# A change to a kernel

A Trainium2 kernel in raw Bass. Each change is traced through the code before it is run; then its result is given, and at the end why.

## The inputs

The reference program's inputs, by name, type and shape:

~~~text
x: float32 [3125, 64]
src: int32 [103125]
dst: int32 [103125]
edge_type_500: int32 [103125]
edge_type_8: int32 [103125]
edge_weight: float32 [103125]
L0_gnn_edge_W: float32 [3, 129, 64]
L0_gnn_edge_b: float32 [3, 64]
L0_gnn_node_W: float32 [3, 128, 64]
L0_gnn_node_b: float32 [3, 64]
L1_gnn_W_enc: float32 [64, 64]
L1_gnn_b_enc: float32 [64]
L1_gnn_W_rel: float32 [8, 64, 64]
L1_gnn_W_self: float32 [64, 64]
L1_gnn_bias: float32 [64]
L2_gnn_W1l: float32 [64, 64]
L2_gnn_b1: float32 [64]
L2_gnn_W1r: float32 [64, 64]
L2_gnn_W2l: float32 [64, 64]
L2_gnn_b2: float32 [64]
L2_gnn_W2r: float32 [64, 64]
L3_gnn_relation_embed: float32 [500, 64]
L3_gnn_ln_gamma: float32 [2, 64]
L3_gnn_ln_beta: float32 [2, 64]
L3_gnn_W_h: float32 [2, 64, 128]
L3_gnn_W_t: float32 [2, 64, 128]
L3_gnn_W_r: float32 [2, 64, 128]
L3_gnn_att_h: float32 [2, 2, 64]
L3_gnn_att_t: float32 [2, 2, 64]
L3_gnn_att_r: float32 [2, 2, 64]
L3_gnn_W_o: float32 [2, 128, 64]
~~~

## The kernel

This version passes the check below. Parts that the changes do not touch are left out, as marked.

~~~python
import numpy as np
import concourse.bass as bass
from concourse import mybir
from contextlib import ExitStack
FP32, BF16, FP16 = mybir.dt.float32, mybir.dt.bfloat16, mybir.dt.float16
I32, I16, U32 = mybir.dt.int32, mybir.dt.int16, mybir.dt.uint32
ALU = mybir.AluOpType
ACT = mybir.ActivationFunctionType
AX = mybir.AxisListType
ds = bass.ds
P = 128
D = 64
NODES = 3125
EDGES = 103125
BLK = -(-NODES // P)
ROWS = -(-EDGES // P)
RTILES = -(-ROWS // P)
TAIL = EDGES - (ROWS - 1) * P
GRP = 13
STEPS = ROWS // GRP
QUARTERS = 375
CHUNKS = 4 * QUARTERS
assert CHUNKS >= (EDGES + BLK * BLK * (P - 1)) // P + 3 * BLK and GRP * STEPS == ROWS
KT = -(-CHUNKS // P)
NONE = 255
BIG = 3.0e38
# ... lines 27 to 35 stand in the diff
        self.h, self.at = handle, 0
def after(eng, sem, value, apart=False):
    if not isinstance(value, int):
        eng.wait_ge(sem.h, value)
        if apart or eng.engine == mybir.EngineType.Pool:
            eng.nop(nofuse=True)
    elif value > 0:
        eng.wait_ge(sem.h, value)
class Program:
    def __init__(self, nc, ctx, ins, out):
        self.nc, self.ctx, self.ins, self.out = nc, ctx, ins, out
        self.sems = {}
        self.names = {}
    def sb(self, name, shape, dt, ctx=None):
        self.names[name] = n = self.names.get(name, 0) + 1
        return (ctx or self.ctx).enter_context(self.nc.sbuf_tensor(f"{name}_{n}", shape, dt))
    def ps(self, name, shape, ctx, dt=FP32):
# ... lines 53 to 62 left out
def chain(eng, sem, ops):
    for op in ops:
        op().then_inc(sem.h, 1)
        sem.at += 1
        eng.wait_ge(sem.h, sem.at)
def constants(p):
# ... lines 69 to 74 left out
    p.upper = p.sb("upper", [P, P], FP32)
    p.ones = p.sb("ones", [P, P], FP32)
    p.onesb = p.sb("onesb", [P, 2], BF16)
    made, ready = p.sem("iotas"), p.sem("dve")
    with p.block() as block:
        @block.gpsimd
        def _(eng):
            eng.iota(p.row[:], [[1, P]], base=0, channel_multiplier=0,
                     allow_small_or_imprecise_dtypes=True).then_inc(made.h, 1)
            eng.iota(p.col[:], [[P, 8]], base=0, channel_multiplier=1,
                     allow_small_or_imprecise_dtypes=True).then_inc(made.h, 1)
            made.at += 2
        @block.vector
        def _(eng):
            eng.wait_ge(made.h, 2)
# ... lines 90 to 100 left out
def load_edges(p, s):
    nc, ins = p.nc, p.ins
    ctx = ExitStack()
    with ctx:
        raw = p.sb("raw", [P, 4, RTILES, P], I32, ctx)
        part = p.sb("part", [P, 6, RTILES, P], I32, ctx)
# ... lines 107 to 113 left out
        full = RTILES - 1
        last = ROWS - 1 - full * P
        with p.block() as block:
            @block.gpsimd
            def _(eng):
                eng.memset(raw[:, 0:2, full, :], 31 * P).then_inc(filled.h, 1)
                eng.memset(raw[:, 2:4, full, :], 0).then_inc(filled.h, 1)
                eng.memset(frow[:, 3, full, :], 0.0).then_inc(filled.h, 1)
                filled.at += 3
            @block.sync
            def _(eng):
                eng.wait_ge(filled.h, f0 + 3)
                for i, a in enumerate(srcs + [ins["edge_weight"]]):
# ... lines 127 to 131 left out
                    eng.dma_start(to[last:last + 1, full, 0:TAIL],
                                  a[(ROWS - 1) * P:EDGES].unsqueeze(0)).then_inc(loaded.h, 16)
# ... lines 134 to 175 left out
            def _(eng):
                for i in range(7):
                    for j in range(RTILES):
# ... lines 179 to 183 left out
                        eng.copy(to, turned[:, n % 2, 0:k]).then_inc(got.h, 1)
# ... lines 185 to 189 left out
def count_buckets(p, s):
    nc = p.nc
    ctx = ExitStack()
    with ctx:
# ... lines 194 to 198 left out
        with p.block() as block:
            @block.vector
            def _(eng):
                eng.memset(s.before[:, 0, :], 0.0)
                def step(g, h):
                    after(eng, pe, p0 + g - 1 if not (isinstance(g, int) and g < 2) else 0)
                    one_hot_columns(eng, so[:, h], s.edge_cols[:, 0, ds(g * GRP, GRP)], p).then_inc(v.h, 1)
                    one_hot_columns(eng, do_[:, h], s.edge_cols[:, 1, ds(g * GRP, GRP)], p).then_inc(v.h, 1)
# ... lines 207 to 213 left out
                for b in range(BLK):
                    h = s.before[:, 1:ROWS + 1, b]
                    eng.tensor_tensor_scan(h, s.ones_row[:], h, 0.0, ALU.mult, ALU.add).then_inc(v.h, 1)
# ... lines 217 to 219 left out
            def _(eng):
                def step(g, h):
                    after(eng, v, v0 + 2 * g + 2)
                    after(eng, act, a0 + g - 1 if not (isinstance(g, int) and g < 2) else 0)
                    for c in range(GRP):
                        mm = eng.matmul(counts[h][0:BLK, c * BLK:(c + 1) * BLK], so[:, h, c, :],
                                        do_[:, h, c, :], start=True, stop=True)
                    mm.then_inc(pe.h, 1)
# ... lines 228 to 246 left out
    ctx = ExitStack()
# ... lines 248 to 263 left out
        v, pe, ld, pool = p.sem("dve"), p.sem("pe"), p.sem("loaded"), p.sem("pool")
# ... lines 265 to 335 left out
def relation_scores(p, s):
    nc, ins = p.nc, p.ins
    ctx = ExitStack()
    W = HEADS * D
    with ctx:
# ... lines 341 to 348 left out
        v, pe, ld, act = p.sem("dve"), p.sem("pe"), p.sem("loaded"), p.sem("act")
        v0, p0, l0, a0 = v.at, pe.at, ld.at, act.at
        last = RELS_BIG - (RB - 1) * P
        with p.block() as block:
# ... lines 353 to 365 left out
            def _(eng):
                eng.wait_ge(ld.h, l0 + 64)
                for j in range(RB):
                    mm = eng.transpose(ps[:, j * P:(j + 1) * P], rel[:, j, :], p.ident[:])
                mm.then_inc(pe.h, 1)
                eng.wait_ge(v.h, v0 + 2)
                for j in range(RB):
                    for l in range(LAYERS):
                        mm = eng.matmul(po[:, j, l * W:(l + 1) * W], relT[0:D, j, :], wr[:, l, :],
                                        start=True, stop=True)
                mm.then_inc(pe.h, 1)
# ... lines 377 to 405 left out
def sort_edges(p, s):
    nc = p.nc
    ctx = ExitStack()
    GE = GRP * P
    with ctx:
# ... lines 411 to 432 left out
        hot, lookd, ready = p.sem("sort_hot"), p.sem("sort_found"), p.sem("sort_ready")
# ... lines 434 to 436 left out
        L, S = p.sem("dve_sort"), STEPS
        with p.block() as block:
# ... lines 439 to 460 left out
            def _(eng):
# ... lines 462 to 469 left out
                def step(g, h, first):
# ... lines 471 to 480 left out
                    one_hot_columns(eng, dox[:, h], s.edge_cols[:, 1, ds(g * GRP, GRP)], p).then_inc(hot.h, 1)
# ... lines 482 to 500 left out
                    eng.tensor_reduce(recs[:, h, :, 4:8],
                                      relg[h][:, 0:GRP * 12].rearrange("p (c i r) -> p c r i", i=3, r=4),
                                      AX.X, ALU.add).then_inc(ready.h, 1)
                body(eng, step)
            @block.tensor
            def _(eng):
                def step(g, h, first):
# ... lines 508 to 510 left out
                    for c in range(GRP):
# ... lines 512 to 514 left out
                        for t in range(RB):
                            mm = eng.matmul(relg[h][:, c * 12:(c + 1) * 12], tyT[:, h, t, c * P:(c + 1) * P],
                                            s.rel_parts[:, t].rearrange("p i r -> p (i r)"),
                                            start=(t == 0), stop=(t == RB - 1))
                    mm.then_inc(lookd.h, 1)
# ... lines 520 to 529 left out
                body(eng, step)
                for h in range(2):
                    eng.wait_ge(sent[h].h, 16 * GRP * S // 2)
def load_sorted(p, s):
    nc = p.nc
    ctx = ExitStack()
    with ctx:
        mixed = p.sb("mixed", [P, CHUNKS], FP32, ctx)
        rows = p.sb("rows", [P, 3, KT, P], FP16, ctx)
        parts = p.sb("ew_parts", [P, 3, CHUNKS], FP32, ctx)
# ... lines 540 to 545 stand in the diff
        with p.block() as block:
            @block.sync
            def _(eng):
                eng.dma_start(s.e[:].rearrange("p k r -> p (k r)"),
                              s.sorted_d[0:P * CHUNKS, :].rearrange("(p k) r -> p (k r)", p=P)
                              ).then_inc(ld.h, 16)
                for i in range(2):
                    eng.dma_start(blocks[:, i], s.blocks_d[i, 0:CHUNKS].partition_broadcast(P)).then_inc(ld.h, 16)
                eng.wait_ge(act.h, a0 + 3 * KT)
                full = KT - 1
                for i in range(3):
                    to = s.pos_rows[i]
                    eng.dma_start(to[0:full * P * P].rearrange("(j p e) -> p j e", p=P, e=P),
                                  rows[:, i, 0:full, :]).then_inc(ld.h, 16)
                    n = CHUNKS - full * P
                    eng.dma_start(to[full * P * P:CHUNKS * P].rearrange("(p e) -> p e", e=P),
                                  rows[0:n, i, full, :]).then_inc(ld.h, 16)
                eng.wait_ge(act.h, a0 + 6 * KT)
# ... lines 564 to 572 stand in the diff
            def _(eng):
                eng.wait_ge(ld.h, l0 + 48)
                chain(eng, v, [lambda: eng.scalar_tensor_tensor(
                    mixed[:], s.e[:, :, 2], float(P), s.e[:, :, 0], ALU.mult, ALU.add)])
                chain(eng, v, [
                    lambda: eng.tensor_copy(near[:], s.e[:, :, 3]),
                    lambda: eng.tensor_copy(parts[:, 0], near[:]),
                    lambda: eng.tensor_tensor(parts[:, 2], s.e[:, :, 3], near[:], ALU.subtract),
                    lambda: eng.tensor_copy(near[:], parts[:, 2]),
                    lambda: eng.tensor_copy(parts[:, 1], near[:]),
# ... lines 583 to 595 stand in the diff
            def _(eng):
                eng.wait_ge(v.h, v0 + 7)
                for i in range(6):
                    for j in range(KT):
                        n = i * KT + j
                        k = min(P, CHUNKS - j * P)
                        of = (parts[:, i - 3, j * P:j * P + k] if i > 2 else mixed[:, j * P:j * P + k] if i == 2
                              else s.e[:, j * P:j * P + k, i])
                        after(eng, act, a0 + n - 1 if n >= 2 else 0)
                        eng.transpose(ps[0:k, n % 2, 0:P], of, p.ident[:]).then_inc(pe.h, 1)
                        pe.at += 1
            @block.scalar
            def _(eng):
                for i in range(6):
                    for j in range(KT):
                        n = i * KT + j
                        k = min(P, CHUNKS - j * P)
# ... lines 613 to 616 left out
GB = 5
def linear(p, s, of, K, layers, setup=None):
    nc = p.nc
    ctx = ExitStack()
    with ctx:
# ... lines 622 to 627 left out
        G, NL = BLK // GB, len(layers)
        NO = len(op)
        with p.block() as block:
            @block.gpsimd
            def _(eng):
                def step(g):
                    if not isinstance(g, int):
                        after(eng, pe, g + p0)
                    eng.tensor_copy(held[:], of[:, ds(g * GB, GB), :]).then_inc(pool.h, 1)
# ... lines 637 to 641 left out
            def _(eng):
                with eng.Fori(0, G) as g:
                    after(eng, pool, g + (q0 + 1))
                    for b in range(GB):
                        mm = eng.transpose(tp[:, b * P:(b + 1) * P], held[:, b, :], p.ident[:])
                    mm.then_inc(pe.h, 1)
                    after(eng, v, g + (v0 + 1))
                    for n, (w, bias, N, func, out) in enumerate(layers):
                        if n >= NO:
                            after(eng, act, g * NL + (a0 + n - NO + 1))
                        for b in range(GB):
                            mm = eng.matmul(op[n % NO][:, b * N:(b + 1) * N], turned[0:K, b * P:(b + 1) * P],
                                            w, start=True, stop=bias is None)
                            if bias is not None:
                                mm = eng.matmul(op[n % NO][:, b * N:(b + 1) * N], p.ones[0:1, :], bias,
                                                start=False, stop=True)
                        mm.then_inc(mm_done.h, 1)
# ... lines 659 to 676 left out
def fetch(p, pairs):
    ld = p.sem("loaded")
    with p.block() as block:
        @block.sync
        def _(eng):
            for to, of in pairs:
                eng.dma_start(to, of).then_inc(ld.h, 16)
                ld.at += 16
            eng.wait_ge(ld.h, ld.at)
def on_vector(p, ops):
    v = p.sem("dve")
    with p.block() as block:
        @block.vector
        def _(eng):
            chain(eng, v, [lambda op=op: op(eng) for op in ops])
def split_stage(p, x, parts):
    on_vector(p, [
        lambda e: e.tensor_copy(parts[0], x),
        lambda e: e.tensor_tensor(x, x, parts[0], ALU.subtract),
        lambda e: e.tensor_copy(parts[1], x),
        lambda e: e.tensor_tensor(parts[2], x, parts[1], ALU.subtract)])
def layernorm(p, x, out, tmp, gamma=None, beta=None):
    ctx = ExitStack()
# ... lines 700 to 737 left out
def load_words(p, eng, table, t, count):
    of = p.ctl[32 * table:32 * table + 1, ds(t * CTL, count * CTL)]
    _, words = p.nc.values_load_multi_w_load_instructions(
        of, [eng.engine], min_val=0, max_val=WORD,
        skip_runtime_bounds_check_because="the table is computed here from block numbers that are clamped to 0..24")
    return words
def dst_at(words, q, most):
    return (words[0] % LOW if q == 0 else words[q]).with_bounds(min_val=0, max_val=most)
def src_at(words, most):
    return (words[0] >> 16).with_bounds(min_val=0, max_val=most)
def edge_pass(p, s, rows, cols, field, hot_dt, table, banks, hot_parts, gather, scatter, G_shape,
              vector=None, scalar=None, finish=None, pool=None, free_when_made=False, H=2, turn_dt=BF16, extra=None):
    nc = p.nc
    ctx = ExitStack()
    NR, NH = len(rows), len(hot_parts)
    ND = NR + (1 if extra else 0)
    with ctx:
        idx = p.sb("idx", [P, 4, NR, 4 * P], FP16, ctx)
        hotT = p.sb("hotT", [P, 2, NH, 4 * P], turn_dt, ctx)
        hot = p.sb("hot", [P, 2, 4, P], hot_dt, ctx)
# ... lines 758 to 760 left out
        if banks:
            acc = p.ps("acc", [P, banks * 512], ctx)
        G = G_shape(ctx)
        idx_in = [p.sem(f"positions_{c}") for c in range(4)]
        turned, hots = p.sem("gather_hot"), p.sem("scatter_hot")
        gathered, taken, made, scattered = (p.sem(x) for x in ("gathered", "taken", "made", "scattered"))
# ... lines 767 to 776 left out
        def scatter_positions(eng, t, c, field):
            eng.tensor_copy(place[:, c % 2].unsqueeze(2), s.e[:, ds(t * 4, 4), field:field + 1]).then_inc(placed.h, 1)
            later(eng, placed, pl0, t + 1)
        env = dict(scatter_positions=scatter_positions, placed=placed, place=place, idx=idx, hotT=hotT, hot=hot, acc=acc if banks else None, G=G, later=later,
                   gathered=gathered, taken=taken, made=made, scattered=scattered, hots=hots,
                   g0=g0, t0=t0, m0=m0, sc0=sc0, h0=h0)
        with p.block() as block:
            @block.sync
            def _(eng):
                def step(t, c):
# ... lines 787 to 791 left out
                    if extra:
                        if not isinstance(t, int) or t >= 4:
                            later(eng, gathered, g0, t * H - 3 * H)
                        eng.dma_start(extra[0][0:EW, c], extra[1][:, ds(t * (4 * P), 4 * P)]).then_inc(idx_in[c].h, 16)
# ... lines 796 to 851 left out
            def _(eng):
                for b in range(banks):
                    eng.matmul(acc[:, b * 512:(b + 1) * 512], s.zeros[:, 0:P], s.zeros[:], start=True, stop=True,
                               skip_group_check=True)
                def step(t, c, held, gathers=True, scatters=True):
# ... lines 857 to 865 left out
                    for h in range(H):
                        if gathers:
                            later(eng, made if free_when_made else taken, m0 if free_when_made else t0,
                                  t * H + h - H + 1)
                            gather(eng, c, h, at, env).then_inc(gathered.h, 1)
                        if scatters:
                            later(eng, made, m0, t * H + h - H + 1)
                            scatter(eng, c, h, was, env).then_inc(scattered.h, 1)
# ... lines 874 to 877 left out
                with eng.Fori(1, Q // 4) as i:
                    held = None
                    for c in range(4):
                        held = step(i * 4 + c, c, held, scatters=scatter is not None)
                held = None
                for t in range(Q // 4 * 4, Q):
                    held = step(t, t % 4, held, scatters=scatter is not None)
                if scatter is not None:
                    step(Q, Q % 4, held, gathers=False)
                    scattered.at += pairs
                gathered.at += pairs
        placed.at += Q
        if not free_when_made:
            taken.at += pairs
        if scatter is not None:
            made.at += pairs
def gnn_layer(p, s, l, degrees):
# ... lines 895 to 921 stand in the diff
                j = (2 * c + h) % 4
                env["later"](eng, env["made"], env["m0"], t * 2 + h - 3)
                env["later"](eng, env["gathered"], env["g0"], t * 2 + h + 1)
                eng.tensor_reduce(sums[:, j], env["G"][h][:, 0:6 * D].rearrange("p (k q f) -> p k f q", q=3, f=D),
                                  AX.X, ALU.add).then_inc(env["taken"].h, 1)
        def scalar(eng, t, c, env):
            for h in range(2):
# ... lines 929 to 963 stand in the diff
            for h in range(2):
# ... lines 965 to 996 stand in the diff
            for h in range(2):
# ... lines 998 to 1006 stand in the diff
    ctx = ExitStack()
    with ctx:
        sums = p.sb("sums", [P, 2, 4, HEADS], FP32, ctx)
        offs = p.sb("offs", [P, 2, 4, P], FP32, ctx)
        same = p.sb("same", [P, 2, 4, P], FP32, ctx)
        steps, topped, offset, sames = (p.sem(x) for x in ("score_steps", "topped", "offset", "same"))
        sd0, to0, of0, sa0 = steps.at, topped.at, offset.at, sames.at
        def gather(eng, c, h, at, env):
            for k in range(2):
                q = 2 * h + k
                for side in range(2):
                    mm = eng.matmul(env["G"][h][:, k * 6:(k + 1) * 6], env["hotT"][:, c % 2, side, q * P:(q + 1) * P],
                                    s.small[side][:, ds(dst_at(at, q, 24 * SMALL) if side else src_at(at, 24 * SMALL), 6)], start=(side == 0), stop=(side == 1))
            return mm
        def pool(eng, t, c, env):
# ... lines 1022 to 1027 left out
            eng.tensor_scalar(offs[:, c % 2], same[:, c % 2], BIG, -BIG, ALU.mult, ALU.add).then_inc(offset.h, 1)
        def vector(eng, t, c, env):
            o = c % 2
            for h in range(2):
                env["later"](eng, env["gathered"], env["g0"], t * 2 + h + 1)
                eng.tensor_reduce(sums[:, o, 2 * h:2 * h + 2], env["G"][h][:, 0:12].rearrange(
                    "p (k i r) -> p k r i", i=3, r=HEADS), AX.X, ALU.add).then_inc(env["taken"].h, 1)
            env["later"](eng, env["taken"], env["t0"], t * 2 + 2)
            eng.tensor_tensor(sums[:, o], sums[:, o], s.e[:, ds(t * 4, 4), 4 + 2 * l:6 + 2 * l],
                              ALU.add).then_inc(steps.h, 1)
            env["later"](eng, steps, sd0, t * 2 + 1)
            eng.scalar_tensor_tensor(sums[:, o], sums[:, o], 0.01, sums[:, o], ALU.mult, ALU.max).then_inc(steps.h, 1)
            env["later"](eng, steps, sd0, t * 2 + 2)
            eng.tensor_copy(s.score[:, ds(t * 4, 4), :], sums[:, o])
            words = load_words(p, eng, 3, t, 1)
            env["later"](eng, offset, of0, t + 1)
            for q in range(4):
                at = src_at(words, 24 * SMALL) * (P // SMALL)
                for h in range(HEADS):
# ... lines 1047 to 1049 left out
                    eng.scalar_tensor_tensor(best, offs[:, o, q], sums[:, o, q, h:h + 1], best,
                                             ALU.add, ALU.max).then_inc(topped.h, 1)
        edge_pass(p, s, [s.pos_rows[0], s.pos_rows[1]], None, None, BF16, 3, 0,
                  [(0, 0), (1, 0)], gather, None, lambda c: [p.ps("G", [P, 512], c) for _ in range(2)],
# ... lines 1054 to 1058 left out
def reduce_tops(p, s):
    ctx = ExitStack()
    with ctx:
# ... lines 1062 to 1065 left out
        with p.block() as block:
            @block.gpsimd
            def _(eng):
                def step(b):
                    if not isinstance(b, int):
                        after(eng, pe, b + p0)
                    for h in range(HEADS):
                        eng.tensor_copy(held[:, h, :], s.top[h][:, ds(b * P, P)]).then_inc(pool.h, 1)
# ... lines 1074 to 1078 left out
            def _(eng):
                with eng.Fori(0, BLK) as b:
                    after(eng, pool, b * HEADS + (q0 + HEADS))
                    for h in range(HEADS):
                        mm = eng.transpose(ps[:, 0, h * P:(h + 1) * P], held[:, h, :], p.ident[:])
                    mm.then_inc(pe.h, 1)
# ... lines 1085 to 1094 left out
def exp_pass(p, s):
    ctx = ExitStack()
    with ctx:
        sums = p.sb("sums", [P, 4, 2, HEADS], FP32, ctx)
        less = p.sb("less", [P, 4, 2, HEADS], FP32, ctx)
        msgs = p.sb("msgs", [P, 4, 2, HEADS], FP32, ctx)
        lessed = p.sem("lessed")
        le0 = lessed.at
        def gather(eng, c, h, at, env):
            for k in range(2):
                q = 2 * h + k
                mm = eng.matmul(env["G"][h][:, k * 6:(k + 1) * 6], env["hotT"][:, c % 2, 0, q * P:(q + 1) * P],
                                s.small[0][:, ds(src_at(at, 24 * SMALL), 6)], start=True, stop=True)
            return mm
        def scatter(eng, c, h, at, env):
            j = (2 * (c - 1) + h) % 4
            for k in range(2):
                q = 2 * h + k
                mm = eng.matmul(env["acc"][:, ds(src_at(at, 24 * SMALL), HEADS)], env["hot"][:, (c - 1) % 2, q, :], msgs[:, j, k, :],
                                start=False, stop=False, skip_group_check=True)
            return mm
        def vector(eng, t, c, env):
            for h in range(2):
                j = (2 * c + h) % 4
                env["later"](eng, env["gathered"], env["g0"], t * 2 + h + 1)
                eng.tensor_reduce(sums[:, j], env["G"][h][:, 0:12].rearrange(
                    "p (k i r) -> p k r i", i=3, r=HEADS), AX.X, ALU.add).then_inc(env["taken"].h, 1)
# ... lines 1122 to 1125 left out
        def scalar(eng, t, c, env):
            for h in range(2):
# ... lines 1128 to 1131 left out
                eng.activation(msgs[:, j], less[:, j], ACT.Exp).then_inc(env["made"].h, 1)
        def finish(eng, env):
            act = p.sem("act")
            eng.copy(s.z[:], env["acc"][:, 0:BLK * SMALL].rearrange("p (b i) -> p b i", i=SMALL)[:, :, 0:HEADS]).then_inc(act.h, 1)
            act.at += 1
        edge_pass(p, s, [s.pos_rows[0]], None, 0, FP32, 3, 1, [(0, 0)],
                  gather, scatter, lambda c: [p.ps("G", [P, 512], c) for _ in range(2)], vector, scalar,
                  {"scalar": finish})
        lessed.at += 2 * QUARTERS
def spread_pass(p, s, out):
    ctx = ExitStack()
    table = out.rearrange("p b f -> p (b f)")
    W = HEADS * D
    Q = QUARTERS
    with ctx:
        idx = p.sb("idx", [P, 4, 4 * P], FP16, ctx)
        hotT = p.sb("hotT", [P, 2, 4 * P], FP32, ctx)
        hot = p.sb("hot", [P, 2, 4, P], FP32, ctx)
        place = p.sb("place", [P, 2, 4], FP32, ctx)
        share = p.sb("share", [P, 2, 4 * HEADS], FP32, ctx)
        msgs = p.sb("msgs", [P, 2, 4, W], FP32, ctx)
        acc = p.sb("acc", [P, BLK * W], FP32, ctx)
        G = [[p.ps("G", [P, 512], ctx) for _ in range(2)] for _ in range(2)]
        S = [p.ps("S", [P, 512], ctx) for _ in range(2)]
# ... lines 1156 to 1158 left out
        made = [p.sem("made_a"), p.sem("made_b")]
# ... lines 1160 to 1168 left out
        with p.block() as block:
# ... lines 1170 to 1180 left out
            def _(eng):
                def step(t, c):
                    reach(eng, hots, h0, t - 1)
                    eng.tensor_copy(place[:, c % 2].unsqueeze(2), s.e[:, ds(t * 4, 4), 0:1]).then_inc(placed.h, 1)
# ... lines 1185 to 1192 left out
            def _(eng):
                def gather_hot(t, c):
# ... lines 1195 to 1199 left out
                    eng.tensor_scalar(hotT[:, c % 2], idx[:, c], p.col[:, 0:1], None, ALU.is_equal).then_inc(turned.h, 1)
                def fold(t, c):
# ... lines 1202 to 1205 left out
                    eng.tensor_tensor(to, S[c % 2][:, 0:W], to, ALU.add).then_inc(folded.h, 1)
                def step(t, c):
# ... lines 1208 to 1218 left out
                    eng.tensor_tensor(msgs[:, c % 2, 0:2].rearrange("p q (r f) -> p (q r) f", f=D),
                                      G[c % 2][0][:, 0:2 * W].rearrange("p (k f) -> p k f", f=D),
                                      share[:, c % 2, 0:2 * HEADS].unsqueeze(2).to_broadcast([P, 2 * HEADS, D]),
                                      ALU.mult).then_inc(made[0].h, 1)
                eng.memset(acc[:], 0.0).then_inc(folded.h, 1)
# ... lines 1224 to 1240 left out
            def _(eng):
                def step(t, c):
# ... lines 1243 to 1249 left out
                    op.then_inc(made[1].h, 1)
# ... lines 1251 to 1253 left out
            def _(eng):
                def gather(t, c, at):
                    reach(eng, turned, tu0, t + 1)
                    for b in range(2):
                        reach(eng, made[b], m0[b], t - 1)
                        for k in range(2):
                            q = 2 * b + k
                            mm = eng.matmul(G[c % 2][b][:, k * W:(k + 1) * W], hotT[:, c % 2, q * P:(q + 1) * P],
                                            table[:, ds(dst_at(at, q, 24 * W), W)], start=True, stop=True)
                        mm.then_inc(gathered[b].h, 1)
                def scatter(t, c):
                    reach(eng, hots, h0, t + 1)
                    reach(eng, folded, f0, t)
                    for q in range(4):
                        if q % 2 == 0:
                            reach(eng, made[q // 2], m0[q // 2], t + 1)
                        mm = eng.matmul(S[c % 2][:, 0:W], hot[:, c % 2, q, :], msgs[:, c % 2, q, :],
                                        start=(q == 0), stop=(q == 3))
                    mm.then_inc(scattered.h, 1)
                def step(t, c):
                    gather(t, c, load_words(p, eng, 2, t, 1))
                    if not isinstance(t, int) or t > 0:
                        scatter(t - 1, c - 1)
                quarters(eng, step)
                scatter(Q - 1, Q - 1)
                scattered.at += Q
                for b in range(2):
                    gathered[b].at += Q
def message_net(p, s):
# ... lines 1283 to 1289 stand in the diff
        bsd = p.sb("bsd", [1, 3, 2, D], FP32, ctx)
# ... lines 1291 to 1314 stand in the diff
        layernorm(p, s.cat[:, :, 0:D], s.x[:], s.cat[:, :, D:2 * D])
def relation_net(p, s):
    ins = p.ins
    ctx = ExitStack()
    with ctx:
        s.wide = [p.sb(f"wide{r}", [P, BLK * 3 * D], BF16, ctx) for r in range(RELS)]
        own = p.sb("own", [P, BLK, D], FP32, ctx)
        first = ExitStack()
        with first:
            u = p.sb("u_r", [P, BLK, P], FP32, first)
            wenc = p.sb("wenc", [D, D], FP32, first)
            wself = p.sb("wself", [D, D], FP32, first)
            wrel = p.sb("wrel", [D, RELS // 2, 2, D], FP32, first)
            bs = p.sb("bs_r", [1, 2, D], FP32, first)
# ... lines 1329 to 1333 left out
            linear(p, s, s.cat, D, [(wself[:], bs[:, 1], D, ACT.Copy, own)])
            for i in range(RELS // 2):
                linear(p, s, s.cat, D, [(wrel[:, i].rearrange("d b f -> d (b f)"), None, 2 * D, ACT.Copy, u)])
                for k in range(2):
                    w = s.wide[2 * i + k][:].rearrange("p (b q f) -> p b q f", q=3, f=D)
                    split_stage(p, u[:, :, k * D:(k + 1) * D], [w[:, :, q, :] for q in range(3)])
        relation_pass(p, s)
        a, b = s.cat[:, :, 0:D], s.cat[:, :, D:2 * D]
        on_vector(p, [lambda e: e.tensor_tensor(b, b, own[:], ALU.add),
                      lambda e: e.tensor_scalar(b, b, 0.0, None, ALU.max),
                      lambda e: e.tensor_tensor(a, a, b, ALU.add),
                      lambda e: e.tensor_tensor(a, a, s.x[:], ALU.add)])
        layernorm(p, a, s.x[:], b)
def sage_net(p, s):
# ... lines 1348 to 1354 stand in the diff
        on_vector(p, [lambda e: e.tensor_copy(a, s.x[:]),
                      lambda e: e.tensor_scalar(s.deg[:], s.deg[:], 1.0, None, ALU.max),
                      lambda e: e.reciprocal(s.deg[:], s.deg[:])])
        fetch(p, [(w[0:D, 0], ins["L2_gnn_W1r"]), (w[D:P, 0], ins["L2_gnn_W1l"]),
# ... lines 1359 to 1366 stand in the diff
        layernorm(p, a, s.x[:], b)
def attention_net(p, s):
    ins = p.ins
    ctx = ExitStack()
    W = HEADS * D
    with ctx:
        s.score = p.sb("score", [P, CHUNKS, HEADS], FP32, ctx)
        ent = p.sb("ent", [P, BLK, D], FP32, ctx)
        s.ah = p.sb("ah", [P, BLK, D], FP32, ctx)
        s.most = p.sb("most", [P, BLK, HEADS], FP32, ctx)
# ... lines 1377 to 1379 left out
        s.small = [p.sb(f"small{i}", [P, BLK * SMALL], BF16, ctx) for i in range(2)]
# ... lines 1381 to 1395 left out
        for l in range(LAYERS):
# ... lines 1397 to 1399 left out
            first = ExitStack()
# ... lines 1401 to 1430 left out
def load_nodes(p, s):
    v, ld = p.sem("dve"), p.sem("loaded")
    v0 = v.at
    full, rest = BLK - 1, NODES - (BLK - 1) * P
    with p.block() as block:
# ... lines 1436 to 1440 left out
        def _(eng):
            eng.wait_ge(v.h, v0 + 3)
            x = p.ins["x"]
            eng.dma_start(s.x[:, 0:full, :], x[0:full * P, :].rearrange("(b q) f -> q b f", q=P)).then_inc(ld.h, 16)
            eng.dma_start(s.x[0:rest, full, :], x[full * P:NODES, :]).then_inc(ld.h, 16)
            ld.at += 32
            eng.wait_ge(ld.h, ld.at)
def store_nodes(p, s, out):
    ld = p.sem("loaded")
    full, rest = BLK - 1, NODES - (BLK - 1) * P
    with p.block() as block:
        @block.sync
        def _(eng):
            eng.dma_start(out[0:full * P, :].rearrange("(b q) f -> q b f", q=P), s.x[:, 0:full, :]).then_inc(ld.h, 16)
            eng.dma_start(out[full * P:NODES, :], s.x[0:rest, full, :]).then_inc(ld.h, 16)
# ... lines 1456 to 1459 left out
def build(nc, ins, out, debug=None):
    ctx = ExitStack()
    with ctx:
# ... lines 1463 to 1471 left out
        first = ExitStack()
        with first:
# ... lines 1474 to 1476 left out
            s.before = p.sb("before", [BLK, ROWS + 1, BLK], FP32, first)
# ... lines 1478 to 1481 left out
            with p.block() as block:
                @block.gpsimd
                def _(eng):
# ... lines 1485 to 1487 left out
                    eng.memset(s.empty[:, :, 0:2], float(NONE)).then_inc(pool.h, 1)
# ... lines 1489 to 1493 left out
        s.pos_rows = [p.dram(f"pos_rows{i}", [CHUNKS * P], FP16) for i in range(3)]
        s.ew_rows = p.dram("ew_rows_d", [EW, CHUNKS * P], BF16)
        s.e = p.sb("e", [P, CHUNKS, REC], FP32)
        p.ctl = p.sb("ctl", [P, (QUARTERS + 1) * CTL], I32)
        s.x = p.sb("x_now", [P, BLK, D], FP32)
        s.cat = p.sb("cat", [P, BLK, P], FP32)
        s.deg = p.sb("deg", [P, BLK], FP32)
# ... lines 1501 to 1528 left out
~~~

## The check

Each version is built for the chip and then run in the instruction-level simulator with its race detector on. The run must end, and the outputs must be finite and agree with the reference within bounds. A version can fail by a data race, a semaphore race, a deadlock, NaN or inf, wrong values, a read of memory that it has not written, or a refusal by the build. The simulator fills memory that was never written with NaN and refuses most reads of bytes that still belong to an earlier tile.

## Change 1, to the kernel above

~~~diff
--- before.py
+++ after.py
@@ -27,9 +27,11 @@
 REC = 8
 CTL = 4
 LOW, WORD = 0x8000, 0x7fffffff
-EW = 9
+EW = 3
 RELS, RELS_BIG, HEADS, LAYERS = 8, 500, 2, 2
 SMALL = 8
+WIDE, FIVE = 102, 5
+LAST = 4 * 512 + 4 * WIDE
 RB = -(-RELS_BIG // P)
 class Counted:
     def __init__(self, handle):
@@ -540,6 +542,7 @@
         near = p.sb("ew_near", [P, CHUNKS], BF16, ctx)
         ew_rows = p.sb("ew_rows", [P, 3, KT, P], BF16, ctx)
         blocks = p.sb("blocks", [P, 3, CHUNKS], FP32, ctx)
+        fives = p.sb("fives", [P, CHUNKS], FP32, ctx)
         ps = p.ps("rowp", [P, 2, 512], ctx)
         ld, v, pe, act = (p.sem(x) for x in ("loaded", "dve", "pe", "act"))
         l0, v0, p0, a0 = ld.at, v.at, pe.at, act.at
@@ -564,9 +567,9 @@
                 for i in range(EW):
                     to = s.ew_rows[i]
                     eng.dma_start(to[0:full * P * P].rearrange("(j p e) -> p j e", p=P, e=P),
-                                  ew_rows[:, i // 3, 0:full, :]).then_inc(ld.h, 16)
+                                  ew_rows[:, i, 0:full, :]).then_inc(ld.h, 16)
                     eng.dma_start(to[full * P * P:CHUNKS * P].rearrange("(p e) -> p e", e=P),
-                                  ew_rows[0:n, i // 3, full, :]).then_inc(ld.h, 16)
+                                  ew_rows[0:n, i, full, :]).then_inc(ld.h, 16)
                 ld.at += 48 + 96 + 32 * EW
                 eng.wait_ge(ld.h, ld.at)
             @block.vector
@@ -583,13 +586,24 @@
                     lambda: eng.tensor_tensor(parts[:, 2], parts[:, 2], near[:], ALU.subtract),
                     lambda: eng.memset(p.ctl[:], 0)])
                 src, dst = 0, 1
-                for table, plus, times in ((0, D, 3 * D), (1, D, D), (2, 2 * D, 2 * D), (3, SMALL, SMALL)):
+                chain(eng, v, [lambda: eng.tensor_scalar(fives[:], blocks[:, dst, :], float(FIVE), 512.0 - FIVE * WIDE,
+                                                         ALU.is_ge, ALU.mult)])
+                for k in range(2, BLK // FIVE):
+                    chain(eng, v, [
+                        lambda: eng.tensor_scalar(blocks[:, 2, :], blocks[:, dst, :], float(k * FIVE),
+                                                  512.0 - FIVE * WIDE, ALU.is_ge, ALU.mult),
+                        lambda: eng.tensor_tensor(fives[:], fives[:], blocks[:, 2, :], ALU.add)])
+                for table, plus, times in ((0, WIDE, 3 * D), (1, WIDE, P), (2, 2 * D, 2 * D), (3, SMALL, SMALL)):
                     q = 32 * table
                     at = blocks[q:q + 1, 2, :]
                     first = at.rearrange("o (t c) -> o t c", c=4)[:, :, 0:1]
                     of = blocks[q:q + 1, src, :].rearrange("o (t c) -> o t c", c=4)[:, :, 0:1]
+                    if plus == WIDE:
+                        chain(eng, v, [lambda: eng.scalar_tensor_tensor(
+                            at, blocks[q:q + 1, dst, :], float(plus), fives[q:q + 1], ALU.mult, ALU.add)])
+                    else:
+                        chain(eng, v, [lambda: eng.tensor_scalar(at, blocks[q:q + 1, dst, :], float(plus), None, ALU.mult)])
                     chain(eng, v, [
-                        lambda: eng.tensor_scalar(at, blocks[q:q + 1, dst, :], float(plus), None, ALU.mult),
                         lambda: eng.scalar_tensor_tensor(first, of, 65536.0 * times, first, ALU.mult, ALU.add),
                         lambda: eng.tensor_copy(p.ctl[q:q + 1, 0:QUARTERS * CTL], at)])
             @block.tensor
@@ -895,27 +909,25 @@
     ctx = ExitStack()
     with ctx:
         sums = p.sb("sums", [P, 4, 2, D], FP32, ctx)
-        msgs = p.sb("msgs", [P, 4, 2, D], FP32, ctx)
+        msgs = p.sb("msgs", [P, 4, 2, WIDE], FP32, ctx)
+        on_vector(p, [lambda e: e.memset(msgs[:], 0.0), lambda e: e.memset(msgs[:, :, :, D:D + 1], 1.0)])
         def gather(eng, c, h, at, env):
             for k in range(2):
                 q = 2 * h + k
                 for side in range(2):
                     mm = eng.matmul(env["G"][h][:, k * 3 * D:(k + 1) * 3 * D],
                                     env["hotT"][:, c % 2, side, q * P:(q + 1) * P],
-                                    s.table3[side][:, ds(dst_at(at, q, 24 * D) * 3 if side else src_at(at, 24 * 3 * D), 3 * D)],
+                                    s.table3[side][:, ds(dst_at(at, q, LAST) * 2 if side else src_at(at, 24 * 3 * D), 3 * D)],
                                     start=(side == 0), stop=False)
-                mm = eng.matmul(env["G"][h][:, k * 3 * D:k * 3 * D + D], s.ew_now[:, c, q * P:(q + 1) * P],
-                                s.we9[:, l, :], start=False, stop=True)
+                mm = eng.matmul(env["G"][h][:, k * 3 * D:(k + 1) * 3 * D], s.ew_now[:, c, q * P:(q + 1) * P],
+                                s.we3[:, l].rearrange("p q f -> p (q f)"), start=False, stop=True)
             return mm
         def scatter(eng, c, h, at, env):
             j = (2 * (c - 1) + h) % 4
             for k in range(2):
                 q = 2 * h + k
-                mm = eng.matmul(env["acc"][:, ds(dst_at(at, q, 24 * D), D)], env["hot"][:, (c - 1) % 2, q, :], msgs[:, j, k, :],
+                mm = eng.matmul(env["acc"][:, ds(dst_at(at, q, LAST), WIDE)], env["hot"][:, (c - 1) % 2, q, :], msgs[:, j, k, :],
                                 start=False, stop=False, skip_group_check=True)
-                if degrees:
-                    mm = eng.matmul(env["acc"][:, 4 * 512:5 * 512][:, ds(dst_at(at, q, 24 * D) >> 6, 1)], env["hot"][:, (c - 1) % 2, q, :],
-                                    p.ones[:, 0:1], start=False, stop=False, skip_group_check=True)
             return mm
         def vector(eng, t, c, env):
             for h in range(2):
@@ -929,35 +941,37 @@
                 j = (2 * c + h) % 4
                 env["later"](eng, env["taken"], env["t0"], t * 2 + h + 1)
                 env["later"](eng, env["scattered"], env["sc0"], t * 2 + h - 3)
-                eng.activation(msgs[:, j], sums[:, j], ACT.Relu).then_inc(env["made"].h, 1)
+                eng.activation(msgs[:, j, :, 0:D], sums[:, j], ACT.Relu).then_inc(env["made"].h, 1)
         def finish(eng, env):
             act = p.sem("act")
-            eng.copy(s.cat[:, :, D:2 * D], env["acc"][:, 0:BLK * D].rearrange("p (b f) -> p b f", f=D)).then_inc(act.h, 1)
+            eng.copy(cat_five(s), by_five(env["acc"])[:, :, :, 0:D]).then_inc(act.h, 1)
             act.at += 1
             if degrees:
-                eng.copy(s.deg[:], env["acc"][:, 2048:2048 + BLK]).then_inc(act.h, 1)
+                eng.copy(s.deg[:].rearrange("p (g j) -> p g j", j=FIVE).unsqueeze(3), by_five(env["acc"])[:, :, :, D:D + 1]
+                         ).then_inc(act.h, 1)
                 act.at += 1
-        edge_pass(p, s, [s.pos_rows[0], s.pos_rows[1]], None, 1, FP32, 0, 5 if degrees else 4, [(0, 0), (1, 0)], gather, scatter,
+        edge_pass(p, s, [s.pos_rows[0], s.pos_rows[1]], None, 1, FP32, 0, FIVE, [(0, 0), (1, 0)], gather, scatter,
                   lambda c: [p.ps("G", [P, 512], c) for _ in range(2)], vector, scalar, {"scalar": finish}, extra=(s.ew_now, s.ew_rows))
 def relation_pass(p, s):
     ctx = ExitStack()
     with ctx:
-        msgs = p.sb("msgs", [P, 4, 2, 3 * D], BF16, ctx)
+        msgs = p.sb("msgs", [P, 4, 2, 3, WIDE], BF16, ctx)
+        on_vector(p, [lambda e: e.memset(msgs[:], 0.0)])
         def gather(eng, c, h, at, env):
             for k in range(2):
                 q = 2 * h + k
                 for r in range(RELS):
                     mm = eng.matmul(env["G"][h][:, k * 3 * D:(k + 1) * 3 * D],
                                     env["hotT"][:, c % 2, r, q * P:(q + 1) * P],
-                                    s.wide[r][:, ds(src_at(at, 24 * D) * 3, 3 * D)], start=(r == 0), stop=(r == RELS - 1))
+                                    s.wide[r][:, ds(src_at(at, 24 * 3 * D), 3 * D)], start=(r == 0), stop=(r == RELS - 1))
             return mm
         def scatter(eng, c, h, at, env):
             j = (2 * (c - 1) + h) % 4
             for k in range(2):
                 q = 2 * h + k
                 for part in range(3):
-                    mm = eng.matmul(env["acc"][:, ds(dst_at(at, q, 24 * D), D)], env["hot"][:, (c - 1) % 2, q, :],
-                                    msgs[:, j, k, part * D:(part + 1) * D], start=False, stop=False,
+                    mm = eng.matmul(env["acc"][:, ds(dst_at(at, q, LAST), WIDE)], env["hot"][:, (c - 1) % 2, q, :],
+                                    msgs[:, j, k, part], start=False, stop=False,
                                     skip_group_check=True)
             return mm
         def scalar(eng, t, c, env):
@@ -965,32 +979,38 @@
                 j = (2 * c + h) % 4
                 env["later"](eng, env["gathered"], env["g0"], t * 2 + h + 1)
                 env["later"](eng, env["scattered"], env["sc0"], t * 2 + h - 3)
-                op = eng.copy(msgs[:, j], env["G"][h][:, 0:6 * D].rearrange("p (k f) -> p k f", f=3 * D))
+                op = eng.copy(msgs[:, j, :, :, 0:D], env["G"][h][:, 0:6 * D].rearrange("p (k q f) -> p k q f", q=3, f=D))
                 op.then_inc(env["made"].h, 1)
-        edge_pass(p, s, [s.pos_rows[2]], None, 1, BF16, 1, 4, [(0, r) for r in range(RELS)], gather, scatter,
+        edge_pass(p, s, [s.pos_rows[2]], None, 1, BF16, 0, FIVE, [(0, r) for r in range(RELS)], gather, scatter,
                   lambda c: [p.ps("G", [P, 512], c) for _ in range(2)], None, scalar, {"scalar": sums_out(p, s)},
                   free_when_made=True)
+def by_five(acc):
+    return acc[:, 0:FIVE * 512].rearrange("p (g r) -> p g r", r=512)[:, :, 0:FIVE * WIDE].rearrange(
+        "p g (j k) -> p g j k", k=WIDE)
+def cat_five(s):
+    return s.cat[:, :, D:2 * D].rearrange("p (g j) f -> p g j f", j=FIVE)
 def sums_out(p, s):
     def finish(eng, env):
         act = p.sem("act")
-        eng.copy(s.cat[:, :, D:2 * D], env["acc"][:, 0:BLK * D].rearrange("p (b f) -> p b f", f=D)).then_inc(act.h, 1)
+        eng.copy(cat_five(s), by_five(env["acc"])[:, :, :, 0:D]).then_inc(act.h, 1)
         act.at += 1
     return finish
 def neighbour_pass(p, s, table):
     ctx = ExitStack()
     with ctx:
-        msgs = p.sb("msgs", [P, 4, 2, D], FP32, ctx)
+        msgs = p.sb("msgs", [P, 4, 2, WIDE], FP32, ctx)
+        on_vector(p, [lambda e: e.memset(msgs[:], 0.0)])
         def gather(eng, c, h, at, env):
             for k in range(2):
                 q = 2 * h + k
-                mm = eng.matmul(env["G"][h][:, k * D:(k + 1) * D], env["hotT"][:, c % 2, 0, q * P:(q + 1) * P],
-                                table[:, ds(src_at(at, 24 * D), D)], start=True, stop=True)
+                mm = eng.matmul(env["G"][h][:, k * P:(k + 1) * P], env["hotT"][:, c % 2, 0, q * P:(q + 1) * P],
+                                table[:, ds(src_at(at, 24 * P), P)], start=True, stop=True)
             return mm
         def scatter(eng, c, h, at, env):
             j = (2 * (c - 1) + h) % 4
             for k in range(2):
                 q = 2 * h + k
-                mm = eng.matmul(env["acc"][:, ds(dst_at(at, q, 24 * D), D)], env["hot"][:, (c - 1) % 2, q, :],
+                mm = eng.matmul(env["acc"][:, ds(dst_at(at, q, LAST), WIDE)], env["hot"][:, (c - 1) % 2, q, :],
                                 msgs[:, j, k, :], start=False, stop=False, skip_group_check=True)
             return mm
         def scalar(eng, t, c, env):
@@ -998,9 +1018,9 @@
                 j = (2 * c + h) % 4
                 env["later"](eng, env["gathered"], env["g0"], t * 2 + h + 1)
                 env["later"](eng, env["scattered"], env["sc0"], t * 2 + h - 3)
-                eng.copy(msgs[:, j], env["G"][h][:, 0:2 * D].rearrange("p (k f) -> p k f", f=D)
+                eng.copy(msgs[:, j, :, 0:D], env["G"][h][:, 0:2 * P].rearrange("p (k f) -> p k f", f=P)[:, :, 0:D]
                          ).then_inc(env["made"].h, 1)
-        edge_pass(p, s, [s.pos_rows[0]], None, 1, FP32, 1, 4, [(0, 0)], gather, scatter,
+        edge_pass(p, s, [s.pos_rows[0]], None, 1, FP32, 1, FIVE, [(0, 0)], gather, scatter,
                   lambda c: [p.ps("G", [P, 512], c) for _ in range(2)], None, scalar, {"scalar": sums_out(p, s)},
                   free_when_made=True, turn_dt=FP32)
 def score_pass(p, s, l):
@@ -1283,7 +1303,7 @@
     ins = p.ins
     ctx = ExitStack()
     with ctx:
-        s.table3 = [p.sb(f"table_m{i}", [P, BLK * 3 * D], BF16, ctx) for i in range(2)]
+        s.table3 = [p.sb("table_m0", [P, BLK * 3 * D], BF16, ctx), p.sb("table_m1", [P, 2 * FIVE * 512], BF16, ctx)]
         u = p.sb("u_m", [P, BLK, P], FP32, ctx)
         wsd = p.sb("wsd", [D, 3, 2, D], FP32, ctx)
         wn = p.sb("wn", [P, 3, D], FP32, ctx)
@@ -1291,24 +1311,27 @@
         bn = p.sb("bn", [1, 3, D], FP32, ctx)
         we = p.sb("we", [1, 3, D], FP32, ctx)
         we_parts = p.sb("we_parts", [1, 3, 3, D], BF16, ctx)
-        s.we9 = p.sb("we9", [P, 3, D], BF16, ctx)
+        s.we3 = p.sb("we3", [P, 3, 3, D], BF16, ctx)
         s.ew_now = p.sb("ew_now", [P, 4, 4 * P], BF16, ctx)
         ew = ins["L0_gnn_edge_W"]
-        on_vector(p, [lambda e: e.memset(bsd[:], 0.0), lambda e: e.memset(s.we9[:], 0.0),
+        on_vector(p, [lambda e: e.memset(bsd[:], 0.0), lambda e: e.memset(s.we3[:], 0.0),
                       lambda e: e.memset(s.ew_now[:], 0.0), lambda e: e.tensor_copy(s.cat[:, :, 0:D], s.x[:])])
         fetch(p, [(wsd[:, l], ew[l, 0:2 * D, :].rearrange("(s d) f -> d s f", d=D)) for l in range(3)]
               + [(wn[:], ins["L0_gnn_node_W"].rearrange("l k f -> k l f")),
                  (bsd[:, :, 0, :], ins["L0_gnn_edge_b"].unsqueeze(0)),
                  (bn[:], ins["L0_gnn_node_b"].unsqueeze(0))]
               + [(we[:, l], ew[l, 2 * D:2 * D + 1, :]) for l in range(3)])
-        split_stage(p, we[:], [we_parts[:, i] for i in range(3)])
-        fetch(p, [(s.we9[3 * i + j:3 * i + j + 1], we_parts[:, j]) for i in range(3) for j in range(3)])
+        split_stage(p, we[:], [we_parts[:, :, i] for i in range(3)])
+        fetch(p, [(s.we3[i:i + 1], we_parts[:]) for i in range(3)])
         for l in range(3):
             linear(p, s, s.cat, D, [(wsd[:, l].rearrange("d s f -> d (s f)"),
                                      bsd[:, l].rearrange("o s f -> o (s f)"), 2 * D, ACT.Copy, u)])
-            for side in range(2):
-                parts = s.table3[side][:].rearrange("p (b q f) -> p b q f", q=3, f=D)
-                split_stage(p, u[:, :, side * D:(side + 1) * D], [parts[:, :, q, :] for q in range(3)])
+            parts = s.table3[0][:].rearrange("p (b q f) -> p b q f", q=3, f=D)
+            split_stage(p, u[:, :, 0:D], [parts[:, :, q, :] for q in range(3)])
+            parts = s.table3[1][:].rearrange("p (g r) -> p g r", r=1024)[:, :, 0:FIVE * 2 * WIDE].rearrange(
+                "p g (j k) -> p g j k", k=2 * WIDE)
+            split_stage(p, u[:, :, D:2 * D].rearrange("p (g j) f -> p g j f", j=FIVE),
+                        [parts[:, :, :, q * D:(q + 1) * D] for q in range(3)])
             gnn_layer(p, s, l, l == 0)
             linear(p, s, s.cat, P, [(wn[:, l], bn[:, l], D, ACT.Relu, s.cat[:, :, 0:D])])
         on_vector(p, [lambda e: e.tensor_tensor(s.cat[:, :, 0:D], s.cat[:, :, 0:D], s.x[:], ALU.add)])
@@ -1348,7 +1371,6 @@
     ins = p.ins
     ctx = ExitStack()
     with ctx:
-        u = p.sb("u_s", [P, BLK, D], FP32, ctx)
         w = p.sb("w_s", [P, 2, D], FP32, ctx)
         bs = p.sb("bs_s", [1, 2, D], FP32, ctx)
         a, b = s.cat[:, :, 0:D], s.cat[:, :, D:2 * D]
@@ -1359,8 +1381,7 @@
                   (w[0:D, 1], ins["L2_gnn_W2r"]), (w[D:P, 1], ins["L2_gnn_W2l"]),
                   (bs[:, 0], ins["L2_gnn_b1"].unsqueeze(0)), (bs[:, 1], ins["L2_gnn_b2"].unsqueeze(0))])
         for i in range(2):
-            on_vector(p, [lambda e: e.tensor_copy(u[:], a)])
-            neighbour_pass(p, s, u[:].rearrange("p b f -> p (b f)"))
+            neighbour_pass(p, s, s.cat[:].rearrange("p b f -> p (b f)"))
             on_vector(p, [lambda e: e.tensor_tensor(b, b, s.deg[:].unsqueeze(2).to_broadcast([P, BLK, D]), ALU.mult)])
             linear(p, s, s.cat, P, [(w[:, i], bs[:, i], D, ACT.Relu, a)])
         on_vector(p, [lambda e: e.tensor_tensor(a, a, s.x[:], ALU.add)])
~~~

### Trace

1. The diff, hunk by hunk.
 - Constants: `EW` 9→3, `WIDE=102`, `FIVE=5`, `LAST = 4*512+4*102 = 2456`.
 - `load_sorted`: new FP32 tile `fives` [P, 1500]; the `ew_rows` DRAM copies index `i` instead of `i // 3`.
 - Control words: `fives` is built on the vector queue; tables 0 and 1 use `plus=WIDE`, and table 1 `times` goes from D to P.
 - `gnn_layer`: `msgs` is 102 wide with ones in column 64; the gather uses `LAST` and `we3`; scatter windows are 102 wide; the degree matmul goes; `finish` uses `by_five`; `acc` has 5 banks.
 - `relation_pass`: 102-wide messages, and table 0 in place of 1.
 - `neighbour_pass`: 102-wide messages, and gathers of 128 columns straight from `s.cat`.
 - `message_net`: `table_m1` is [P, 5120] BF16 with blocks at stride 204; `we3` replaces `we9`.
 - `sage_net`: `u` is removed.

2. `EW=3`. Count on `ld`: the wait is `48 + 96 + 32 * EW` = 240. The copies are 3 for `e` and `blocks` (48), 6 for positions (96) and 6 for edge weights (96), which is 240. The sources `ew_rows[:, i]` for i=0..2 are the three parts, each produced under the wait `a0 + 6 * KT`. This closes.

3. `we3`. Are products preserved when nine rows become three? `we_parts[:, :, i]` is [1, 3, D], matching `we[:]`. Row i of `we3` receives all of `we_parts`, so weight part i multiplies all three parts of W into the three G column groups, which the vector reduce over q sums. All nine products survive. The full 192-column output with `start=False` covers what the two sides wrote. Rows 3..127 of `we3` and `ew_now` are memset to zero. This closes.

4. Accumulator geometry. Block b=5g+j is to sit at 512g+102j. For j=4 the window is 408..509, inside one bank; for b=24 it is 2456..2557, below 2560. Banks: 5 for `acc` plus 2 for G is 7 of 8. The Trainium skill's page on PSUM gives one bank per matmul output, and a window at the intended address obeys it. Columns 64..101 of `msgs` are memset (zeros, plus ones at column 64 in the first net), so extra columns add zero. Fine at the intended addresses.

5. `fives`. `tensor_scalar(fives, blocks[dst], 5.0, 2.0, is_ge, mult)` gives 2 for b≥5, and k=2,3,4 add 2 for b≥10, 15, 20. Hence `fives` = 2·(b//5), and 102b+2(b//5) = 512g+102j. For b=7: 714+2 = 716 = 512+204. Each op runs in `chain`, which waits on `v` after each, so `blocks[:, 2, :]` is not reused too early. The tensor queue's wait `v0 + 7` counts the 1+6 ops before the `ctl` memset, which did not move.

6. `table_m1`. Word times 2 is 1024g+204j; the tile views groups of 1024 and blocks of 204, with 192 columns written in each. The largest read is 4912+192 = 5104 ≤ 5120. At exact addresses only written columns are read. Twelve columns after each block (16 at the end of a group) are written by no printed line, so exactness matters.

7. Are the addresses exact after packing? `first = of * 65536*times + first` runs through `scalar_tensor_tensor` into `at`, which is `blocks[q:q+1, 2, :]`, and `blocks` is FP32. The Trainium skill's page on VectorE states that compute is FP32 internally and integers are exact only below 2^24. Only then does `tensor_copy` convert to the I32 `ctl`.
 - Before: table 0 held dst·64 with src·192·65536. At src=24 that is 301,989,888, above 2^28, where fp32 spacing is 32; a multiple of 64 survives exactly. Table 1 likewise had multiples of 64.
 - Now the low part is 102b+2(b//5), only even in general.
 - src=1: 12,582,912 + up to 2456 is below 2^24: exact.
 - src=2: 25,165,824, spacing 2: even values survive.
 - src=3: 37,748,736, above 2^25, spacing 4. With b=1 the sum ends in 102 = 25.5·4, a tie, and becomes 104 (to even; 100 otherwise).
 - src=11: 138,412,032, above 2^27, spacing 16. With b=4, 408 = 25.5·16 becomes 416 under ties to even.
 - src=24, spacing 32: 102 becomes 96; 2456 = 76.75·32 becomes 2464.

8. Who consumes the damaged low bits? `dst_at` takes `words[0] % LOW if q == 0 else words[q]`. Words 1..3 carry no src and are right; quarter 0 of every step takes the rounded value. 103125 edges over 25×25 block pairs put many chunks at src≥3, and one chunk in four lands in the q=0 place, so hitting it is practically certain unless the graph is degenerate.

9. Effect on the gather. For src=3, b=1, `table3[1]` is read at 208 rather than 204. Features shift by four across all three split parts, and columns 396..399 come from the gap that `split_stage` does not write. Whether those bytes hold NaN or finite leftovers of tiles freed earlier is not decided by the printed lines; `load_sorted` and others have used and released SBUF before.

10. Effect on the scatter. For the same chunk the window opens at 104 rather than 102, so messages land two features late in block 1, and the degree one lands at column 66 of the window instead of 64. The degree for those edges is lost. With 416 the window spans 416..517 and crosses into the next bank; with 2464 it ends at 2566, past 2560. Such accesses could be stopped as illegal, but `with_bounds(max_val=most)` alone does not show that.

11. Table 1: src·128·65536 at src=4 is 33,554,432, which is 2^25, spacing 4; 102 again fails, so the neighbour sums are shifted too. Table 2 (multiples of 128, spacing at most 16 at src=24) and table 3 (24·8·65536 = 12,582,912, below 2^24) stay exact. `relation_pass` on table 0 has the same damaged dst. The src half: rounding can move the sum by at most 16 around a small positive low part, and for b=0 the low part is 0 and exact, so `>> 16` stays right.

12. Remaining places. `neighbour_pass` reads `s.cat` in full; the b half reaches only G columns that the copy drops, and `finish` writes b after the pass. `by_five` sliced to `0:D` and `cat_five` both give [P, 5, 5, 64]. Nothing there fails.

13. Weighing. The fp32 packing of a low half that is no longer a multiple of 32 is certain on every schedule and corrupts message sums and degrees. The most direct prospect is finite wrong values; NaN from unwritten gap columns, or a stop on a window leaving its bank or tile, are the alternatives. No race or deadlock was found.

Verdict before the run: it gives wrong values (chance of passing: 3 in 100).

### Result

The version read memory that it had not written, or went out of bounds.

~~~text
RuntimeError: Attempt to read data for sbuf tensor table_m1_1 (id: 79) accessed memory that's potentially conflicting with
  - rows_1 (line 53, 
~~~

## Trying a fix

Steps 7 and 9 hold: a rounded quarter-0 word shifts the table_m1_1 read into unwritten gap columns, whose bytes rows_1 once held. Packing with 4096 keeps words exact: at most 4608 * 4096 + 2456 = 18,876,824, even and below 2^25. Both unpacking helpers must match.

~~~diff
--- before.py
+++ after.py
@@ -27,5 +27,5 @@
 REC = 8
 CTL = 4
-LOW, WORD = 0x8000, 0x7fffffff
+LOW, WORD = 0x1000, 0x7fffffff
 EW = 3
 RELS, RELS_BIG, HEADS, LAYERS = 8, 500, 2, 2
@@ -605,5 +605,5 @@
                         chain(eng, v, [lambda: eng.tensor_scalar(at, blocks[q:q + 1, dst, :], float(plus), None, ALU.mult)])
                     chain(eng, v, [
-                        lambda: eng.scalar_tensor_tensor(first, of, 65536.0 * times, first, ALU.mult, ALU.add),
+                        lambda: eng.scalar_tensor_tensor(first, of, float(LOW * times), first, ALU.mult, ALU.add),
                         lambda: eng.tensor_copy(p.ctl[q:q + 1, 0:QUARTERS * CTL], at)])
             @block.tensor
@@ -759,5 +759,5 @@
     return (words[0] % LOW if q == 0 else words[q]).with_bounds(min_val=0, max_val=most)
 def src_at(words, most):
-    return (words[0] >> 16).with_bounds(min_val=0, max_val=most)
+    return (words[0] >> 12).with_bounds(min_val=0, max_val=most)
 def edge_pass(p, s, rows, cols, field, hot_dt, table, banks, hot_parts, gather, scatter, G_shape,
               vector=None, scalar=None, finish=None, pool=None, free_when_made=False, H=2, turn_dt=BF16, extra=None):
~~~

Every low part fits in 12 bits: 2456, 3072 and 192 are the largest. Table 0 is even below 2^25, and the other tables stay below 2^24, so all four pack exactly and reads end on written columns. No tile, wait or count changes. The main risk is a left-out line that unpacks a word with its own shift of 16; all printed users go through `dst_at` and `src_at`. A hidden second fault in the wide windows is less likely. Chance of passing: 88 in 100.

The patched version passed the check.

The pass confirms that the 4096 packing and both helpers agree; the patched version was not run on a chip. It cures the fault and keeps the wide windows. It gives up room: low parts must now stay below 4096, and the largest table 0 words, above 2^24, are exact only while even. The pass also bears out that no left-out line relied on the old shift. The gap columns stay unwritten but are no longer read.

## Why change 1 failed

The Trainium skill's VectorE page gives the deciding rule: compute is FP32 internally, and integers are exact only below 2^24. Before the change, the low halves of tables 0 and 1 were multiples of 64, coarser than the spacing of 32 at the largest sum, so rounding never touched them. A chip would be harmed too: quarter 0 would gather shifted features and scatter to shifted columns.

The trace in hindsight. Steps 7 and 8 found the true arithmetic. Step 9 found the reach into the gap but left its outcome open: "Whether those bytes hold NaN or finite leftovers of tiles freed earlier is not decided by the printed lines". The check makes either case a failure: memory never written is NaN, and bytes of an earlier tile are refused, so finite leftovers could not be read quietly. Step 6 had already shown gaps that no printed line writes, and step 9 had a read reaching them.

Step 13 is the false one, and the verdict follows it: "The most direct prospect is finite wrong values" ranked the outcome by final damage rather than by which event comes first. The gather matmul precedes the scatter of its messages and any comparison of outputs, so the refused read is met before wrong values can be reported.

Step 10's misplaced windows and lost degrees come from the same rounding. They are absent from the patched version because its low parts stay exact; their effect alone was not run.

To carry over. When a stride inside a word packed through FP32 changes, compare the low half's granularity with the FP32 spacing at the largest packed value. If a rounded address can touch padding that nobody writes, forecast a refused read or NaN before finite wrong values.
